# A change to a kernel

A Trainium2 kernel in Tile for eight cores. Each change is traced through the code before it is run; then its result is given, and at the end why.

## The reference

~~~python
import numpy as np
import jax
import jax.numpy as jnp
def _softmax(x, axis=-1):
    return jax.nn.softmax(x, axis=axis)
def _gelu(x):
    return jax.nn.gelu(x, approximate=True)
def _silu(x):
    return jax.nn.silu(x)
def _sigmoid(x):
    return jax.nn.sigmoid(x)
def _layernorm(x, axis=-1, eps=1e-5):
    m = jnp.mean(x, axis=axis, keepdims=True)
    v = jnp.var(x, axis=axis, keepdims=True)
    return (x - m) / jnp.sqrt(v + eps)
def _scatter_add(tgt, idx, src, axis=0):
    return tgt.at[idx].add(src)
def _segment_sum(src, seg, n):
    return jax.ops.segment_sum(src, seg, n)
kernel_name = 'mk_adj_resnorm_d2_adj_64_15752b'
def setup_float32(seed: int = 0):
    np.random.seed(seed)
    _w = jnp.asarray
    def _rec_inputs():
        import jax
        import jax.numpy as jnp
        _gk = jax.random.key(0)
        x = -0.0005207 + 1.001 * jax.random.normal(jax.random.fold_in(_gk, 1), (16, 1024, 64), jnp.float32)
        _w = (1.0 + jnp.arange(1024, dtype=jnp.float32)) ** -0.5
        _w = _w / _w.mean()
        _pij = jnp.clip(0.015625 * _w[:, None] * _w[None, :], 0.0, 1.0)
        _a = jax.random.uniform(jax.random.fold_in(_gk, 2), (1024, 1024)) < _pij
        _a = jnp.logical_or(_a, jnp.swapaxes(_a, -1, -2))
        _a = jnp.logical_or(_a, jnp.eye(1024, dtype=bool))
        _af = _a.astype(jnp.float32)
        _af = _af * jax.random.uniform(jax.random.fold_in(_gk, 3), (1024, 1024), jnp.float32, 0.05, 1)
        adj = _af
        return x, adj
    x, adj = _rec_inputs()
    def _L0_gnn_setup():
        import jax, jax.numpy as jnp
        import numpy as np
        B, N, C_IN, C_OUT = (16, 2048, 64, 64)
        key = jax.random.key(0)
        ks = jax.random.split(key, 7)
        scale = 1.0 / np.sqrt(C_IN)
        return {'x': jax.random.normal(ks[0], (B, N, C_IN), dtype=jnp.float32), 'adj': jax.random.uniform(ks[1], (N, N), dtype=jnp.float32), 'Wq': jax.random.normal(ks[2], (C_OUT, C_IN), dtype=jnp.float32) * scale, 'bq': jax.random.normal(ks[3], (C_OUT,), dtype=jnp.float32) * scale, 'Wk': jax.random.normal(ks[4], (C_OUT, C_IN), dtype=jnp.float32) * scale, 'bk': jax.random.normal(ks[5], (C_OUT,), dtype=jnp.float32) * scale, 'Wv': jax.random.normal(ks[6], (C_OUT, C_IN), dtype=jnp.float32) * scale}
    _L0_gnn_all = _L0_gnn_setup()
    _L0_gnn_in = {k: v for k, v in _L0_gnn_all.items() if k in ('Wq', 'bq', 'Wk', 'bk', 'Wv', )}
    del _L0_gnn_all
    def _L1_gnn_setup():
        import jax, jax.numpy as jnp
        import numpy as np
        B, N, IN_SIZE, K, OUT = (32, 2048, 64, 2, 64)
        NUM_MATRICES = 2 * K + 1
        key = jax.random.key(0)
        k1, k2, k3, k4 = jax.random.split(key, 4)
        inputs_and_state = jax.random.normal(k1, (B, N, IN_SIZE), dtype=jnp.float32)
        support0 = jax.random.uniform(k2, (N, N), dtype=jnp.float32) / N
        support1 = jax.random.uniform(k3, (N, N), dtype=jnp.float32) / N
        fan_in, fan_out = (IN_SIZE * NUM_MATRICES, OUT)
        std = 1.414 * np.sqrt(2.0 / (fan_in + fan_out))
        weight = jax.random.normal(k4, (fan_in, fan_out), dtype=jnp.float32) * std
        bias = jnp.zeros((OUT,), dtype=jnp.float32)
        return {'inputs_and_state': inputs_and_state, 'support0': support0, 'support1': support1, 'weight': weight, 'bias': bias}
    _L1_gnn_all = _L1_gnn_setup()
    _L1_gnn_in = {k: v for k, v in _L1_gnn_all.items() if k in ('weight', 'bias', )}
    del _L1_gnn_all
    return {
        "x": x,
        "adj": adj,
        "L0_gnn_Wq": _L0_gnn_in["Wq"],
        "L0_gnn_bq": _L0_gnn_in["bq"],
        "L0_gnn_Wk": _L0_gnn_in["Wk"],
        "L0_gnn_bk": _L0_gnn_in["bk"],
        "L0_gnn_Wv": _L0_gnn_in["Wv"],
        "L1_gnn_weight": _L1_gnn_in["weight"],
        "L1_gnn_bias": _L1_gnn_in["bias"],
    }
def reference_float32(x, adj, L0_gnn_Wq, L0_gnn_bq, L0_gnn_Wk, L0_gnn_bk, L0_gnn_Wv, L1_gnn_weight, L1_gnn_bias):
    import jax
    import jax.numpy as jnp
    def _L0_gnn_ref(x, adj, Wq, bq, Wk, bk, Wv):
        import jax, jax.numpy as jnp
        import numpy as np
        B, N, C_IN, C_OUT = (16, 2048, 64, 64)
        Q = jnp.einsum('bnc,oc->bno', x, Wq) + bq
        K = jnp.einsum('bnc,oc->bno', x, Wk) + bk
        V = jnp.einsum('bnc,oc->bno', x, Wv)
        score = jnp.einsum('bnc,bmc->bnm', Q, K)
        score = jax.nn.softmax(score, axis=1)
        score = jnp.einsum('bnm,mc->bnc', score, adj)
        out = jnp.einsum('bnm,bmc->bnc', score, V)
        return out
    def _L1_gnn_ref(inputs_and_state, support0, support1, weight, bias):
        import jax, jax.numpy as jnp
        import numpy as np
        B, N, IN_SIZE, K, OUT = (32, 2048, 64, 2, 64)
        NUM_MATRICES = 2 * K + 1
        x0 = inputs_and_state
        x_stack = [x0]
        for support in (support0, support1):
            x1 = jnp.einsum('ij,bjk->bik', support, x0)
            x_stack.append(x1)
            x_prev, x_curr = (x0, x1)
            for _ in range(2, K + 1):
                x2 = 2.0 * jnp.einsum('ij,bjk->bik', support, x_curr) - x_prev
                x_stack.append(x2)
                x_prev, x_curr = (x_curr, x2)
        x_cat = jnp.concatenate(x_stack, axis=-1)
        out = jnp.einsum('bnf,fo->bno', x_cat, weight) + bias
        return out
    x = _layernorm(x + _L0_gnn_ref(x, adj, L0_gnn_Wq, L0_gnn_bq, L0_gnn_Wk, L0_gnn_bk, L0_gnn_Wv), axis=-1)
    x = _layernorm(x + _L1_gnn_ref(x, adj, adj, L1_gnn_weight, L1_gnn_bias), axis=-1)
    return x
def setup_inputs():
    return {k: jnp.asarray(v).astype(jnp.bfloat16) for k, v in setup_float32(0).items()}
def reference(**inputs):
    out = reference_float32(**{k: v.astype(jnp.float32) for k, v in inputs.items()})
    return jax.tree.map(lambda v: v.astype(jnp.bfloat16), out)
~~~

## The kernel

This version passes the check below.

~~~python
from concourse import mybir
import concourse.bass as bass
from concourse.masks import make_identity
F32 = mybir.dt.float32
BF = mybir.dt.bfloat16
ACT = mybir.ActivationFunctionType
ALU = mybir.AluOpType
AX = mybir.AxisListType
def input_shard_spec():
    return {"x": (("core_a", "core_b", "hbm"), None, None)}
def kernel(tc, ins, outs):
    nc = tc.nc
    E = mybir.EngineType
    with (
        tc.tile_pool(name="const", bufs=1) as cp,
        tc.tile_pool(name="data", bufs=1) as dp,
        tc.tile_pool(name="small", bufs=2) as sp,
        tc.tile_pool(name="psS", bufs=2, space=bass.MemoryType.PSUM) as psS,
        tc.tile_pool(name="psA", bufs=1, space=bass.MemoryType.PSUM) as psA,
        tc.tile_pool(name="psM", bufs=3, space=bass.MemoryType.PSUM) as psM,
    ):
        adjT = dp.tile([128, 8, 8, 128], BF, name="adjT")
        every = [dp.tile([128, 8, 512], BF, name=f"every{b}") for b in range(2)]
        with (
            tc.collective(replica_groups=[list(range(8))], shared_outs=[adjT[:], every[0][:], every[1][:]], sems=3) as cc,
            tc.manual_schedule(engines={E.PE, E.DVE, E.Activation}),
        ):
            body(tc, ins, outs, cc, cp, dp, sp, psS, psA, psM, adjT, every)
def body(tc, ins, outs, cc, cp, dp, sp, psS, psA, psM, adjT, every):
    nc = tc.nc
    x, adj = ins["x"], ins["adj"]
    wq, wk, bk, wv = (ins["L0_gnn_" + k] for k in ("Wq", "Wk", "bk", "Wv"))
    w1, b1 = ins["L1_gnn_weight"], ins["L1_gnn_bias"]
    out = outs[0]
    ident = cp.tile([128, 128], BF, name="ident")
    make_identity(nc, ident[:])
    x_sb = dp.tile([128, 2, 8, 64], BF, name="x_sb")
    wqk = cp.tile([64, 3, 64], BF, name="wqk")
    bk_sb = cp.tile([64, 1], BF, name="bk_sb")
    w1_sb = cp.tile([128, 5, 64], BF, name="w1_sb")
    bias_bc = cp.tile([128, 64], BF, name="bias_bc")
    adj_sb = dp.tile([128, 1024], BF, name="adj_sb")
    xv = x.rearrange("b (p t) c -> p b t c", t=8)
    nc.sync.dma_start(out=x_sb[:, 0], in_=xv[:, 0])
    nc.scalar.dma_start(out=wqk[:, 0, :], in_=wq[:, :])
    nc.scalar.dma_start(out=wqk[:, 1, :], in_=wk[:, :])
    nc.sync.dma_start(out=bk_sb[:, 0:1], in_=bk[:].rearrange("(p f) -> p f", f=1))
    pid = nc.sync.partition_id()
    nc.sync.dma_start(out=adj_sb[:], in_=adj.rearrange("(p t) m -> p t m", t=8)[:, bass.ds(pid, 1), :].rearrange("p t m -> p (t m)"))
    nc.sync.dma_start(out=wqk[:, 2, :], in_=wv[:, :])
    nc.sync.dma_start(out=x_sb[:, 1], in_=xv[:, 1])
    nc.scalar.preload_act_table_set("natural_log_exp_and_others")
    w1v = w1.rearrange("(k c) o -> c k o", c=64)
    nc.gpsimd.dma_start(out=w1_sb[0:64], in_=w1v)
    nc.gpsimd.dma_start(out=w1_sb[64:128], in_=w1v)
    nc.gpsimd.dma_start(out=bias_bc[:], in_=b1[:].rearrange("(f c) -> f c", f=1).broadcast_to([128, 64]))
    cen = cp.tile([128, 128], BF, name="cen")
    nc.vector.memset(cen[:], 0.0)
    nc.vector.memset(cen[0:64, 0:64], -1.0 / 64)
    nc.vector.memset(cen[64:128, 64:128], -1.0 / 64)
    onesblk = cp.tile([128, 2], BF, name="onesblk")
    nc.vector.memset(onesblk[:], 0.0)
    nc.vector.memset(onesblk[0:64, 0:1], 1.0 / 64)
    nc.vector.memset(onesblk[64:128, 1:2], 1.0 / 64)
    eps = cp.tile([128, 1], F32, name="eps")
    nc.vector.memset(eps[:], 1e-5)
    wvblk = cp.tile([128, 128], BF, name="wvblk")
    nc.vector.memset(wvblk[:], 0.0)
    w3blk = cp.tile([128, 3, 128], BF, name="w3blk")
    nc.vector.memset(w3blk[:], 0.0)
    nc.vector.tensor_add(cen[:], cen[:], ident[:])
    at = cp.tile([128, 128], BF, name="at")
    dvec = cp.tile([128, 1], F32, name="dvec")
    xt = [dp.tile([128, 512], BF, name=f"xt{b}") for b in range(2)]
    gt = [dp.tile([128, 1024], BF, name=f"gt{b}") for b in range(2)]
    v_sb = dp.tile([128, 8, 2, 64], BF, name="v_sb")
    negm = cp.tile([128, 2, 8], F32, name="negm")
    ssum = cp.tile([128, 2, 8], F32, name="ssum")
    rsum = cp.tile([128, 2, 8], F32, name="rsum")
    Ex = dp.tile([128, 2, 8, 1024], BF, name="Ex")
    us = dp.tile([128, 2, 8, 64], BF, name="us")
    u1 = dp.tile([128, 8, 64], F32, name="u1")
    def transpose_x(b):
        pst = psM.tile([128, 4, 128], BF, name="mm")
        for i in range(4):
            nc.tensor.transpose(pst[:, i, :], x_sb[:, b, 2 * i : 2 * i + 2, :].rearrange("p h c -> p (h c)"), ident[:])
        nc.vector.tensor_copy(xt[b][:], pst[:].rearrange("a t p -> a (t p)"))
    def g_proj(b):
        for h in range(2):
            psg = psM.tile([128, 512], F32, name="mm")
            nc.tensor.matmul(psg[:], lhsT=at[64 * h : 64 * h + 64, :], rhs=xt[b][64 * h : 64 * h + 64, :], start=True, stop=True)
            if h == 0 and b == 0:
                nc.vector.tensor_scalar(gt[b][:, 0:512], psg[:], dvec[:, 0:1], None, op0=ALU.add)
            else:
                nc.scalar.activation(gt[b][:, 512 * h : 512 * h + 512], psg[:], ACT.Identity, bias=dvec[:, 0:1])
    def v_proj(b):
        psv = psM.tile([128, 8, 64], F32, name="mm")
        for i in range(4):
            nc.tensor.matmul(psv[:, 2 * i : 2 * i + 2], lhsT=xt[b][:, 128 * i : 128 * i + 128], rhs=wvblk[:], start=True, stop=True, skip_group_check=True)
        nc.scalar.copy(v_sb[:, :, b], psv[:])
    S = {}
    def s_mm(b, t):
        S[b, t] = ps = psS.tile([128, 1024], F32, name="S")
        col = 512 * (t % 2) + 128 * (t // 2)
        for h in range(2):
            hs = slice(64 * h, 64 * h + 64)
            nc.tensor.matmul(ps[:, 512 * h : 512 * h + 512], lhsT=gt[b][hs, col : col + 128], rhs=xt[b][hs, :], start=True, stop=True)
    def s_max(b, t):
        nc.vector.tensor_reduce(negm[:, b, t : t + 1], S[b, t][:], axis=AX.X, op=ALU.max, negate=True)
    def s_exp(b, t):
        nc.scalar.activation(Ex[:, b, t, :], S[b, t][:], ACT.Exp, bias=negm[:, b, t : t + 1], accum_out=ssum[:, b, t : t + 1])
    def score(b, t):
        s_mm(b, t)
        s_max(b, t)
        s_exp(b, t)
    transpose_x(0)
    psw = psM.tile([128, 512], F32, name="mm")
    for h in range(2):
        hs = slice(64 * h, 64 * h + 64)
        nc.tensor.matmul(psw[hs, 0:128], lhsT=wqk[:, 1], rhs=wqk[:, 0].unsqueeze(1).broadcast_to([64, 2, 64]), start=True, stop=True, skip_group_check=True)
    nc.scalar.copy(at[:], psw[:, 0:128])
    for h in range(2):
        hs = slice(64 * h, 64 * h + 64)
        nc.tensor.matmul(psw[hs, 192:193], lhsT=wqk[:, 0], rhs=bk_sb[:], start=True, stop=True, skip_group_check=True)
    nc.vector.tensor_copy(dvec[:], psw[:, 192:193])
    g_proj(0)
    s_mm(0, 0)
    s_max(0, 0)
    s_exp(0, 0)
    s_mm(0, 1)
    pt = psM.tile([128, 8, 128], BF, name="mm")
    for tm in range(8):
        nc.tensor.transpose(pt[:, tm, :], adj_sb[:, tm::8], ident[:])
    slot = dp.tile([128, 1024], BF, name="slot")
    nc.vector.tensor_copy(slot[:], pt[:].rearrange("m t n -> m (t n)"))
    inc = cc.remote_dma_broadcast_einops(adjT[:].rearrange("m r t n -> m r (t n)"), slot[:], remote_sem=cc.sems[0], repeat="R p f -> S p R f")
    cc.wait_inc(cc.sems[0], inc, acquire=[adjT[:]])
    s_max(0, 1)
    s_exp(0, 1)
    score(0, 2)
    transpose_x(1)
    score(0, 3)
    psw2 = psM.tile([128, 512], F32, name="mm")
    for h in range(2):
        hs = slice(64 * h, 64 * h + 64)
        nc.tensor.matmul(psw2[hs, 0:64], lhsT=wqk[:, 2], rhs=cen[0:64, 0:64], start=True, stop=True, skip_group_check=True)
        nc.vector.tensor_copy(wvblk[hs, hs], psw2[hs, 0:64])
    g_proj(1)
    score(0, 4)
    v_proj(0)
    v_proj(1)
    score(0, 5)
    w3 = cp.tile([128, 3, 64], F32, name="w3")
    w24 = cp.tile([128, 64], F32, name="w24")
    nc.gpsimd.tensor_add(w24[:], w1_sb[:, 2], w1_sb[:, 4])
    nc.gpsimd.tensor_add(w3[:, 0], w24[:], w24[:])
    nc.gpsimd.tensor_add(w3[:, 1], w1_sb[:, 1], w1_sb[:, 3])
    nc.gpsimd.tensor_sub(w3[:, 2], w1_sb[:, 0], w24[:])
    for h in range(2):
        hs = slice(64 * h, 64 * h + 64)
        nc.gpsimd.tensor_add(w3[hs, 2], w3[hs, 2], ident[hs, hs])
    w3m = cp.tile([128, 4], F32, name="w3m")
    nc.vector.tensor_reduce(w3m[:, 0:3], w3[:], axis=AX.X, op=ALU.add)
    nc.vector.tensor_reduce(w3m[:, 3:4], bias_bc[:], axis=AX.X, op=ALU.add)
    nc.vector.tensor_scalar_mul(w3m[:], w3m[:], 1.0 / 64)
    for k in range(3):
        for h in range(2):
            hs = slice(64 * h, 64 * h + 64)
            nc.gpsimd.tensor_scalar(w3blk[hs, k, hs], w3[hs, k], w3m[hs, k : k + 1], None, op0=ALU.subtract)
    bias_c = cp.tile([128, 64], F32, name="bias_c")
    nc.gpsimd.tensor_scalar(bias_c[:], bias_bc[:], w3m[:, 3:4], None, op0=ALU.subtract)
    ob = [dp.tile([128, 8, 64], BF, name=f"o{b}") for b in range(2)]
    acc = [None, None]
    def u_proj(half):
        pu = psM.tile([128, 4, 2, 64], F32, name="mm")
        for k in range(4):
            for tm in range(8):
                nc.tensor.matmul(pu[:, k], lhsT=adjT[:, 4 * half + k, tm, :], rhs=v_sb[:, tm], start=tm == 0, stop=tm == 7, skip_group_check=True)
        ts = slice(4 * half, 4 * half + 4)
        nc.vector.tensor_tensor(us[:, 0, ts], pu[:, :, 0], rsum[:, 0, ts].unsqueeze(2).broadcast_to([128, 4, 64]), op=ALU.mult)
        nc.scalar.copy(u1[:, ts], pu[:, :, 1])
    def attend_mm(b, t):
        if t == 0:
            acc[b] = psA.tile([128, 512], F32, name="acc")
            nc.tensor.matmul(acc[b][:], lhsT=cen[:], rhs=xt[b][:], start=True, stop=False, skip_group_check=True)
        for h in range(2):
            nc.tensor.matmul(acc[b][64 * h : 64 * h + 64, :], lhsT=us[:, b, t], rhs=Ex[:, b, t, 512 * h : 512 * h + 512], start=False, stop=t == 7, skip_group_check=True)
    def tail(b):
        a = acc[b]
        yc = sp.tile([128, 512], BF, name="yc")
        sq = sp.tile([128, 512], BF, name="sq")
        nc.vector.tensor_copy(yc[:], a[:])
        nc.scalar.activation(sq[:], a[:], ACT.Square)
        yield
        psv = psM.tile([128, 8], F32, name="mm")
        for i in range(4):
            nc.tensor.matmul(psv[:, 2 * i : 2 * i + 2], lhsT=sq[:, 128 * i : 128 * i + 128], rhs=onesblk[:], start=True, stop=True, skip_group_check=True)
        lnv = sp.tile([128, 8], F32, name="lnv")
        rstd = sp.tile([128, 8], F32, name="rstd")
        nc.scalar.activation(lnv[:], psv[:], ACT.Ln, bias=eps[:, 0:1])
        nc.scalar.activation(rstd[:], lnv[:], ACT.Exp, scale=-0.5)
        rb = rstd[:].unsqueeze(2).broadcast_to([128, 8, 64])
        zs = []
        for k in range(3):
            pz = psM.tile([128, 8, 64], F32, name="mm")
            for i in range(4):
                nc.tensor.matmul(pz[:, 2 * i : 2 * i + 2], lhsT=yc[:, 128 * i : 128 * i + 128], rhs=w3blk[:, k], start=True, stop=True, skip_group_check=True)
            z = sp.tile([128, 8, 64], BF if k == 0 else F32, name=f"z{k}")
            nc.vector.tensor_tensor(z[:], pz[:], rb, op=ALU.mult)
            zs.append(z)
            yield
        z2, z1, z0f = zs
        z0 = sp.tile([128, 8, 64], BF, name="z0b")
        nc.gpsimd.tensor_tensor(z0[:], z0f[:], bias_c[:].unsqueeze(1).broadcast_to([128, 8, 64]), op=ALU.add)
        a_sb = sp.tile([128, 8, 64], BF, name="a_sb")
        for g in range(2):
            pa = psM.tile([128, 4, 64], F32, name="mm")
            for k in range(4):
                for tm in range(8):
                    nc.tensor.matmul(pa[:, k], lhsT=adjT[:, 4 * g + k, tm, :], rhs=z2[:, tm], start=tm == 0, stop=tm == 7, skip_group_check=True)
            nc.vector.tensor_tensor(a_sb[:, 4 * g : 4 * g + 4], pa[:], z1[:, 4 * g : 4 * g + 4], op=ALU.add)
            yield
        for g in range(2):
            py = psM.tile([128, 4, 64], F32, name="mm")
            nc.tensor.matmul(py[:], lhsT=ident[:], rhs=z0[:, 4 * g : 4 * g + 4], start=True, stop=False, skip_group_check=True)
            for k in range(4):
                for tm in range(8):
                    nc.tensor.matmul(py[:, k], lhsT=adjT[:, 4 * g + k, tm, :], rhs=a_sb[:, tm], start=False, stop=tm == 7, skip_group_check=True)
            sq2 = sp.tile([128, 4, 64], F32, name="sq2")
            nc.scalar.activation(sq2[:], py[:], ACT.Square)
            ss = sp.tile([128, 4], F32, name="ss")
            nc.vector.tensor_reduce(ss[:], sq2[:], axis=AX.X, op=ALU.add)
            ln2 = sp.tile([128, 4], F32, name="ln2")
            rs2 = sp.tile([128, 4], F32, name="rs2")
            nc.scalar.activation(ln2[:], ss[:], ACT.Ln, bias=eps[:, 0:1], scale=1.0 / 64)
            nc.scalar.activation(rs2[:], ln2[:], ACT.Exp, scale=-0.5)
            nc.vector.tensor_tensor(ob[b][:, 4 * g : 4 * g + 4], py[:], rs2[:].unsqueeze(2).broadcast_to([128, 4, 64]), op=ALU.mult)
            send(b, g)
            yield
    ov = out.rearrange("(r b) (p t) c -> b p r (t c)", b=2, t=8)
    def send(b, g):
        if g == 0:
            return
        inc = cc.remote_dma_broadcast_einops(every[b][:], ob[b][:].rearrange("p t c -> p (t c)"), remote_sem=cc.sems[1 + b], repeat="R p f -> S p R f")
        cc.wait_inc(cc.sems[1 + b], inc, acquire=[every[b][:]])
    score(0, 6)
    score(0, 7)
    score(1, 0)
    nc.vector.reciprocal(rsum[:, 0], ssum[:, 0])
    score(1, 1)
    u_proj(0)
    score(1, 2)
    u_proj(1)
    for t in range(4):
        attend_mm(0, t)
    score(1, 3)
    for t in range(4, 8):
        attend_mm(0, t)
    t0 = tail(0)
    next(t0)
    score(1, 4)
    next(t0)
    next(t0)
    score(1, 5)
    next(t0)
    next(t0)
    score(1, 6)
    next(t0)
    next(t0)
    score(1, 7)
    for t in range(7):
        if t % 2 == 0:
            nc.vector.reciprocal(rsum[:, 1, t : t + 2], ssum[:, 1, t : t + 2]) if t < 6 else nc.vector.reciprocal(rsum[:, 1, 6:7], ssum[:, 1, 6:7])
        nc.gpsimd.tensor_scalar(us[:, 1, t], u1[:, t], rsum[:, 1, t : t + 1], None, op0=ALU.mult)
        attend_mm(1, t)
    nc.vector.reciprocal(rsum[:, 1, 7:8], ssum[:, 1, 7:8])
    nc.vector.tensor_scalar(us[:, 1, 7], u1[:, 7], rsum[:, 1, 7:8], None, op0=ALU.mult)
    attend_mm(1, 7)
    for _ in t0:
        pass
    for _ in tail(1):
        pass
    for b in range(2):
        nc.sync.dma_start(out=ov[b][:, 0:4], in_=every[b][:, 0:4])
        nc.scalar.dma_start(out=ov[b][:, 4:8], in_=every[b][:, 4:8])
~~~

## The check

Each version is built for the chip and then run in the instruction-level simulator with its race detector on. The run must end, and the outputs must be finite and agree with the reference within bounds. A version can fail by a data race, a semaphore race, a deadlock, NaN or inf, wrong values, a read of memory that it has not written, or a refusal by the build. The simulator fills memory that was never written with NaN and refuses most reads of bytes that still belong to an earlier tile. Tile gives a tile its slot at its first write; tiles of one tag take their slots in the order in which the code first writes them, while other ready work may be reordered; a deadlock over slots is found when the kernel is built. The race detector takes semaphore waits and drains, with what follows from them, as order. Queue order serves between TensorE's matmuls and transposes, except in the row-tile case below; on another engine it does not order a compute instruction's write after an earlier compute instruction's read, whatever the distance. It also counts as data races, when nothing orders them, two engines on one PSUM bank and 32-partition quadrant, reads included; two matmuls from different row tiles of one tiling mode into one bank and quadrant; and two Pool instructions in which different Q7 cores both read or both write the same 16 partitions, the cores being counted from each operand's start partition. A wait on an engine's compute instruction covers its earlier compute instructions. Most reads of SBUF or PSUM bytes last written under another tensor's name are refused, padding included.

## Change 1, to the kernel above

~~~diff
--- before.py
+++ after.py
@@ -15,9 +15,8 @@
         tc.tile_pool(name="const", bufs=1) as cp,
         tc.tile_pool(name="data", bufs=1) as dp,
         tc.tile_pool(name="small", bufs=2) as sp,
-        tc.tile_pool(name="psS", bufs=2, space=bass.MemoryType.PSUM) as psS,
-        tc.tile_pool(name="psA", bufs=1, space=bass.MemoryType.PSUM) as psA,
-        tc.tile_pool(name="psM", bufs=3, space=bass.MemoryType.PSUM) as psM,
+        tc.tile_pool(name="psS", bufs=3, space=bass.MemoryType.PSUM) as psS,
+        tc.tile_pool(name="psM", bufs=1, space=bass.MemoryType.PSUM) as psM,
     ):
         adjT = dp.tile([128, 8, 8, 128], BF, name="adjT")
         every = [dp.tile([128, 8, 512], BF, name=f"every{b}") for b in range(2)]
@@ -25,8 +24,8 @@
             tc.collective(replica_groups=[list(range(8))], shared_outs=[adjT[:], every[0][:], every[1][:]], sems=3) as cc,
             tc.manual_schedule(engines={E.PE, E.DVE, E.Activation}),
         ):
-            body(tc, ins, outs, cc, cp, dp, sp, psS, psA, psM, adjT, every)
-def body(tc, ins, outs, cc, cp, dp, sp, psS, psA, psM, adjT, every):
+            body(tc, ins, outs, cc, cp, dp, sp, psS, psM, adjT, every)
+def body(tc, ins, outs, cc, cp, dp, sp, psS, psM, adjT, every):
     nc = tc.nc
     x, adj = ins["x"], ins["adj"]
     wq, wk, bk, wv = (ins["L0_gnn_" + k] for k in ("Wq", "Wk", "bk", "Wv"))
@@ -44,11 +43,11 @@
     nc.sync.dma_start(out=x_sb[:, 0], in_=xv[:, 0])
     nc.scalar.dma_start(out=wqk[:, 0, :], in_=wq[:, :])
     nc.scalar.dma_start(out=wqk[:, 1, :], in_=wk[:, :])
-    nc.sync.dma_start(out=bk_sb[:, 0:1], in_=bk[:].rearrange("(p f) -> p f", f=1))
+    nc.scalar.dma_start(out=bk_sb[:, 0:1], in_=bk[:].rearrange("(p f) -> p f", f=1))
     pid = nc.sync.partition_id()
     nc.sync.dma_start(out=adj_sb[:], in_=adj.rearrange("(p t) m -> p t m", t=8)[:, bass.ds(pid, 1), :].rearrange("p t m -> p (t m)"))
+    nc.sync.dma_start(out=x_sb[:, 1], in_=xv[:, 1])
     nc.sync.dma_start(out=wqk[:, 2, :], in_=wv[:, :])
-    nc.sync.dma_start(out=x_sb[:, 1], in_=xv[:, 1])
     nc.scalar.preload_act_table_set("natural_log_exp_and_others")
     w1v = w1.rearrange("(k c) o -> c k o", c=64)
     nc.gpsimd.dma_start(out=w1_sb[0:64], in_=w1v)
@@ -58,6 +57,10 @@
     nc.vector.memset(cen[:], 0.0)
     nc.vector.memset(cen[0:64, 0:64], -1.0 / 64)
     nc.vector.memset(cen[64:128, 64:128], -1.0 / 64)
+    ones2 = cp.tile([128, 128], BF, name="ones2")
+    nc.vector.memset(ones2[:], 0.0)
+    nc.vector.memset(ones2[0:64, 0:64], 1.0 / 64)
+    nc.vector.memset(ones2[64:128, 64:128], 1.0 / 64)
     onesblk = cp.tile([128, 2], BF, name="onesblk")
     nc.vector.memset(onesblk[:], 0.0)
     nc.vector.memset(onesblk[0:64, 0:1], 1.0 / 64)
@@ -74,82 +77,73 @@
     xt = [dp.tile([128, 512], BF, name=f"xt{b}") for b in range(2)]
     gt = [dp.tile([128, 1024], BF, name=f"gt{b}") for b in range(2)]
     v_sb = dp.tile([128, 8, 2, 64], BF, name="v_sb")
-    negm = cp.tile([128, 2, 8], F32, name="negm")
-    ssum = cp.tile([128, 2, 8], F32, name="ssum")
-    rsum = cp.tile([128, 2, 8], F32, name="rsum")
-    Ex = dp.tile([128, 2, 8, 1024], BF, name="Ex")
-    us = dp.tile([128, 2, 8, 64], BF, name="us")
+    negm = cp.tile([128, 16], F32, name="negm")
+    ssum = cp.tile([128, 16], F32, name="ssum")
+    rsum = cp.tile([128, 16], F32, name="rsum")
+    Ex = dp.tile([128, 16, 1024], BF, name="Ex")
+    us = dp.tile([128, 16, 64], BF, name="us")
     u1 = dp.tile([128, 8, 64], F32, name="u1")
-    def transpose_x(b):
-        pst = psM.tile([128, 4, 128], BF, name="mm")
+    slot = dp.tile([128, 1024], BF, name="slot")
+    P = {}
+    def bank(tag, dtype=F32, shape=(128, 512)):
+        return psM.tile(list(shape), dtype, name=tag)
+    def transpose_x(b, tag):
+        pst = P["xt"] = bank(tag, BF, (128, 4, 128))
         for i in range(4):
             nc.tensor.transpose(pst[:, i, :], x_sb[:, b, 2 * i : 2 * i + 2, :].rearrange("p h c -> p (h c)"), ident[:])
-        nc.vector.tensor_copy(xt[b][:], pst[:].rearrange("a t p -> a (t p)"))
-    def g_proj(b):
-        for h in range(2):
-            psg = psM.tile([128, 512], F32, name="mm")
-            nc.tensor.matmul(psg[:], lhsT=at[64 * h : 64 * h + 64, :], rhs=xt[b][64 * h : 64 * h + 64, :], start=True, stop=True)
-            if h == 0 and b == 0:
-                nc.vector.tensor_scalar(gt[b][:, 0:512], psg[:], dvec[:, 0:1], None, op0=ALU.add)
-            else:
-                nc.scalar.activation(gt[b][:, 512 * h : 512 * h + 512], psg[:], ACT.Identity, bias=dvec[:, 0:1])
-    def v_proj(b):
-        psv = psM.tile([128, 8, 64], F32, name="mm")
+    def xt_out(b):
+        nc.vector.tensor_copy(xt[b][:], P["xt"][:].rearrange("a t p -> a (t p)"))
+    def g_mm(b, h, psg):
+        nc.tensor.matmul(psg, lhsT=at[64 * h : 64 * h + 64, :], rhs=xt[b][64 * h : 64 * h + 64, :], start=True, stop=True)
+    def g_out_act(b, lo, hi, src):
+        nc.scalar.activation(gt[b][:, lo:hi], src, ACT.Identity, bias=dvec[:, 0:1])
+    def g_out_dve(b, lo, hi, src):
+        nc.vector.tensor_scalar(gt[b][:, lo:hi], src, dvec[:, 0:1], None, op0=ALU.add)
+    def v_mm(b, tag):
+        psv = P["v"] = bank(tag)
         for i in range(4):
-            nc.tensor.matmul(psv[:, 2 * i : 2 * i + 2], lhsT=xt[b][:, 128 * i : 128 * i + 128], rhs=wvblk[:], start=True, stop=True, skip_group_check=True)
-        nc.scalar.copy(v_sb[:, :, b], psv[:])
+            nc.tensor.matmul(psv[:, 128 * i : 128 * i + 128], lhsT=xt[b][:, 128 * i : 128 * i + 128], rhs=wvblk[:], start=True, stop=True, skip_group_check=True)
     S = {}
-    def s_mm(b, t):
-        S[b, t] = ps = psS.tile([128, 1024], F32, name="S")
+    def s_mm(k):
+        b, t = divmod(k, 8)
+        S[k] = ps = psS.tile([128, 1024], F32, name="S")
         col = 512 * (t % 2) + 128 * (t // 2)
         for h in range(2):
             hs = slice(64 * h, 64 * h + 64)
             nc.tensor.matmul(ps[:, 512 * h : 512 * h + 512], lhsT=gt[b][hs, col : col + 128], rhs=xt[b][hs, :], start=True, stop=True)
-    def s_max(b, t):
-        nc.vector.tensor_reduce(negm[:, b, t : t + 1], S[b, t][:], axis=AX.X, op=ALU.max, negate=True)
-    def s_exp(b, t):
-        nc.scalar.activation(Ex[:, b, t, :], S[b, t][:], ACT.Exp, bias=negm[:, b, t : t + 1], accum_out=ssum[:, b, t : t + 1])
-    def score(b, t):
-        s_mm(b, t)
-        s_max(b, t)
-        s_exp(b, t)
-    transpose_x(0)
-    psw = psM.tile([128, 512], F32, name="mm")
+    def s_max(k):
+        nc.vector.tensor_reduce(negm[:, k : k + 1], S[k][:], axis=AX.X, op=ALU.max, negate=True)
+    def s_exp(k):
+        nc.scalar.activation(Ex[:, k, :], S[k][:], ACT.Exp, bias=negm[:, k : k + 1], accum_out=ssum[:, k : k + 1])
+    transpose_x(0, "mm")
+    xt_out(0)
+    psw = bank("acc")
     for h in range(2):
         hs = slice(64 * h, 64 * h + 64)
         nc.tensor.matmul(psw[hs, 0:128], lhsT=wqk[:, 1], rhs=wqk[:, 0].unsqueeze(1).broadcast_to([64, 2, 64]), start=True, stop=True, skip_group_check=True)
     nc.scalar.copy(at[:], psw[:, 0:128])
+    psg = psS.tile([128, 1024], F32, name="S")
+    g_mm(0, 0, psg[:, 0:512])
+    g_mm(0, 1, psg[:, 512:1024])
     for h in range(2):
         hs = slice(64 * h, 64 * h + 64)
         nc.tensor.matmul(psw[hs, 192:193], lhsT=wqk[:, 0], rhs=bk_sb[:], start=True, stop=True, skip_group_check=True)
     nc.vector.tensor_copy(dvec[:], psw[:, 192:193])
-    g_proj(0)
-    s_mm(0, 0)
-    s_max(0, 0)
-    s_exp(0, 0)
-    s_mm(0, 1)
-    pt = psM.tile([128, 8, 128], BF, name="mm")
+    g_out_dve(0, 0, 256, psg[:, 0:256])
+    g_out_act(0, 512, 768, psg[:, 512:768])
+    g_out_dve(0, 256, 512, psg[:, 256:512])
+    g_out_act(0, 768, 1024, psg[:, 768:1024])
+    s_mm(0)
+    pt = bank("mm", BF, (128, 8, 128))
     for tm in range(8):
         nc.tensor.transpose(pt[:, tm, :], adj_sb[:, tm::8], ident[:])
-    slot = dp.tile([128, 1024], BF, name="slot")
-    nc.vector.tensor_copy(slot[:], pt[:].rearrange("m t n -> m (t n)"))
+    s_mm(1)
+    nc.scalar.copy(slot[:], pt[:].rearrange("m t n -> m (t n)"))
     inc = cc.remote_dma_broadcast_einops(adjT[:].rearrange("m r t n -> m r (t n)"), slot[:], remote_sem=cc.sems[0], repeat="R p f -> S p R f")
     cc.wait_inc(cc.sems[0], inc, acquire=[adjT[:]])
-    s_max(0, 1)
-    s_exp(0, 1)
-    score(0, 2)
-    transpose_x(1)
-    score(0, 3)
-    psw2 = psM.tile([128, 512], F32, name="mm")
-    for h in range(2):
-        hs = slice(64 * h, 64 * h + 64)
-        nc.tensor.matmul(psw2[hs, 0:64], lhsT=wqk[:, 2], rhs=cen[0:64, 0:64], start=True, stop=True, skip_group_check=True)
-        nc.vector.tensor_copy(wvblk[hs, hs], psw2[hs, 0:64])
-    g_proj(1)
-    score(0, 4)
-    v_proj(0)
-    v_proj(1)
-    score(0, 5)
+    s_max(0)
+    s_exp(0)
+    s_mm(2)
     w3 = cp.tile([128, 3, 64], F32, name="w3")
     w24 = cp.tile([128, 64], F32, name="w24")
     nc.gpsimd.tensor_add(w24[:], w1_sb[:, 2], w1_sb[:, 4])
@@ -160,126 +154,203 @@
         hs = slice(64 * h, 64 * h + 64)
         nc.gpsimd.tensor_add(w3[hs, 2], w3[hs, 2], ident[hs, hs])
     w3m = cp.tile([128, 4], F32, name="w3m")
-    nc.vector.tensor_reduce(w3m[:, 0:3], w3[:], axis=AX.X, op=ALU.add)
-    nc.vector.tensor_reduce(w3m[:, 3:4], bias_bc[:], axis=AX.X, op=ALU.add)
-    nc.vector.tensor_scalar_mul(w3m[:], w3m[:], 1.0 / 64)
-    for k in range(3):
+    bias_c = cp.tile([128, 64], BF, name="bias_c")
+    def w3_means():
+        nc.vector.tensor_reduce(w3m[:, 0:3], w3[:], axis=AX.X, op=ALU.add)
+        nc.vector.tensor_reduce(w3m[:, 3:4], bias_bc[:], axis=AX.X, op=ALU.add)
+        nc.vector.tensor_scalar_mul(w3m[:], w3m[:], 1.0 / 64)
+        for k in range(3):
+            for h in range(2):
+                hs = slice(64 * h, 64 * h + 64)
+                nc.gpsimd.tensor_scalar(w3blk[hs, k, hs], w3[hs, k], w3m[hs, k : k + 1], None, op0=ALU.subtract)
+        nc.gpsimd.tensor_scalar(bias_c[:], bias_bc[:], w3m[:, 3:4], None, op0=ALU.subtract)
+    ob = [dp.tile([128, 8, 64], BF, name=f"o{b}") for b in range(2)]
+    biasb = bias_c[:].unsqueeze(1).broadcast_to([128, 8, 64])
+    def w3_mm(dst, lhs, k, start):
+        for i in range(4):
+            nc.tensor.matmul(dst[:, 128 * i : 128 * i + 128], lhsT=lhs[:, 128 * i : 128 * i + 128], rhs=w3blk[:, k], start=start, stop=False, skip_group_check=True)
+    def wv_mm():
+        psw2 = P["wv"] = bank("mm")
         for h in range(2):
             hs = slice(64 * h, 64 * h + 64)
-            nc.gpsimd.tensor_scalar(w3blk[hs, k, hs], w3[hs, k], w3m[hs, k : k + 1], None, op0=ALU.subtract)
-    bias_c = cp.tile([128, 64], F32, name="bias_c")
-    nc.gpsimd.tensor_scalar(bias_c[:], bias_bc[:], w3m[:, 3:4], None, op0=ALU.subtract)
-    ob = [dp.tile([128, 8, 64], BF, name=f"o{b}") for b in range(2)]
-    acc = [None, None]
-    def u_proj(half):
-        pu = psM.tile([128, 4, 2, 64], F32, name="mm")
-        for k in range(4):
+            nc.tensor.matmul(psw2[hs, 0:64], lhsT=wqk[:, 2], rhs=cen[0:64, 0:64], start=True, stop=True, skip_group_check=True)
+    def wv_out():
+        for h in range(2):
+            hs = slice(64 * h, 64 * h + 64)
+            nc.scalar.copy(wvblk[hs, hs], P["wv"][hs, 0:64])
+    def u_mm(q, tag):
+        if q % 2 == 0:
+            P["u"] = bank(tag, F32, (128, 4, 2, 64))
+        for k in range(2):
             for tm in range(8):
-                nc.tensor.matmul(pu[:, k], lhsT=adjT[:, 4 * half + k, tm, :], rhs=v_sb[:, tm], start=tm == 0, stop=tm == 7, skip_group_check=True)
+                nc.tensor.matmul(P["u"][:, 2 * (q % 2) + k], lhsT=adjT[:, 2 * q + k, tm, :], rhs=v_sb[:, tm], start=tm == 0, stop=tm == 7, skip_group_check=True)
+    def u_out_dve(half):
         ts = slice(4 * half, 4 * half + 4)
-        nc.vector.tensor_tensor(us[:, 0, ts], pu[:, :, 0], rsum[:, 0, ts].unsqueeze(2).broadcast_to([128, 4, 64]), op=ALU.mult)
-        nc.scalar.copy(u1[:, ts], pu[:, :, 1])
-    def attend_mm(b, t):
-        if t == 0:
-            acc[b] = psA.tile([128, 512], F32, name="acc")
-            nc.tensor.matmul(acc[b][:], lhsT=cen[:], rhs=xt[b][:], start=True, stop=False, skip_group_check=True)
+        nc.vector.tensor_tensor(us[:, ts], P["u"][:, :, 0], rsum[:, ts].unsqueeze(2).broadcast_to([128, 4, 64]), op=ALU.mult)
+    def u_out_act(half):
+        nc.scalar.copy(u1[:, 4 * half : 4 * half + 4], P["u"][:, :, 1])
+    def res_mm(b, acc):
+        nc.tensor.matmul(acc, lhsT=cen[:], rhs=xt[b][:], start=True, stop=False, skip_group_check=True)
+    def av_mm(k, acc):
         for h in range(2):
-            nc.tensor.matmul(acc[b][64 * h : 64 * h + 64, :], lhsT=us[:, b, t], rhs=Ex[:, b, t, 512 * h : 512 * h + 512], start=False, stop=t == 7, skip_group_check=True)
-    def tail(b):
-        a = acc[b]
-        yc = sp.tile([128, 512], BF, name="yc")
-        sq = sp.tile([128, 512], BF, name="sq")
-        nc.vector.tensor_copy(yc[:], a[:])
-        nc.scalar.activation(sq[:], a[:], ACT.Square)
-        yield
-        psv = psM.tile([128, 8], F32, name="mm")
-        for i in range(4):
-            nc.tensor.matmul(psv[:, 2 * i : 2 * i + 2], lhsT=sq[:, 128 * i : 128 * i + 128], rhs=onesblk[:], start=True, stop=True, skip_group_check=True)
-        lnv = sp.tile([128, 8], F32, name="lnv")
-        rstd = sp.tile([128, 8], F32, name="rstd")
-        nc.scalar.activation(lnv[:], psv[:], ACT.Ln, bias=eps[:, 0:1])
-        nc.scalar.activation(rstd[:], lnv[:], ACT.Exp, scale=-0.5)
-        rb = rstd[:].unsqueeze(2).broadcast_to([128, 8, 64])
-        zs = []
-        for k in range(3):
-            pz = psM.tile([128, 8, 64], F32, name="mm")
-            for i in range(4):
-                nc.tensor.matmul(pz[:, 2 * i : 2 * i + 2], lhsT=yc[:, 128 * i : 128 * i + 128], rhs=w3blk[:, k], start=True, stop=True, skip_group_check=True)
-            z = sp.tile([128, 8, 64], BF if k == 0 else F32, name=f"z{k}")
-            nc.vector.tensor_tensor(z[:], pz[:], rb, op=ALU.mult)
-            zs.append(z)
-            yield
-        z2, z1, z0f = zs
-        z0 = sp.tile([128, 8, 64], BF, name="z0b")
-        nc.gpsimd.tensor_tensor(z0[:], z0f[:], bias_c[:].unsqueeze(1).broadcast_to([128, 8, 64]), op=ALU.add)
-        a_sb = sp.tile([128, 8, 64], BF, name="a_sb")
-        for g in range(2):
-            pa = psM.tile([128, 4, 64], F32, name="mm")
-            for k in range(4):
-                for tm in range(8):
-                    nc.tensor.matmul(pa[:, k], lhsT=adjT[:, 4 * g + k, tm, :], rhs=z2[:, tm], start=tm == 0, stop=tm == 7, skip_group_check=True)
-            nc.vector.tensor_tensor(a_sb[:, 4 * g : 4 * g + 4], pa[:], z1[:, 4 * g : 4 * g + 4], op=ALU.add)
-            yield
-        for g in range(2):
-            py = psM.tile([128, 4, 64], F32, name="mm")
-            nc.tensor.matmul(py[:], lhsT=ident[:], rhs=z0[:, 4 * g : 4 * g + 4], start=True, stop=False, skip_group_check=True)
-            for k in range(4):
-                for tm in range(8):
-                    nc.tensor.matmul(py[:, k], lhsT=adjT[:, 4 * g + k, tm, :], rhs=a_sb[:, tm], start=False, stop=tm == 7, skip_group_check=True)
-            sq2 = sp.tile([128, 4, 64], F32, name="sq2")
-            nc.scalar.activation(sq2[:], py[:], ACT.Square)
-            ss = sp.tile([128, 4], F32, name="ss")
-            nc.vector.tensor_reduce(ss[:], sq2[:], axis=AX.X, op=ALU.add)
-            ln2 = sp.tile([128, 4], F32, name="ln2")
-            rs2 = sp.tile([128, 4], F32, name="rs2")
-            nc.scalar.activation(ln2[:], ss[:], ACT.Ln, bias=eps[:, 0:1], scale=1.0 / 64)
-            nc.scalar.activation(rs2[:], ln2[:], ACT.Exp, scale=-0.5)
-            nc.vector.tensor_tensor(ob[b][:, 4 * g : 4 * g + 4], py[:], rs2[:].unsqueeze(2).broadcast_to([128, 4, 64]), op=ALU.mult)
-            send(b, g)
-            yield
+            nc.tensor.matmul(acc[64 * h : 64 * h + 64, :], lhsT=us[:, k], rhs=Ex[:, k, 512 * h : 512 * h + 512], start=False, stop=k % 8 == 7, skip_group_check=True)
+    def recip(lo, hi):
+        nc.vector.reciprocal(rsum[:, lo:hi], ssum[:, lo:hi])
+    def us_pool(k):
+        nc.gpsimd.tensor_scalar(us[:, k], u1[:, k - 8], rsum[:, k : k + 1], None, op0=ALU.mult)
+    def hop(dst, rhs, tms, tns, start=False):
+        for k, tn in enumerate(tns):
+            for tm in tms:
+                nc.tensor.matmul(dst[:, 64 * tn : 64 * tn + 64], lhsT=adjT[:, tn, tm, :], rhs=rhs[:, tm], start=start and tm == 0, stop=tm == 7, skip_group_check=True)
+    def ln2(b, py, g):
+        gs = slice(4 * g, 4 * g + 4)
+        pv = py.rearrange("p (t c) -> p t c", c=64)[:, gs]
+        sq2 = sp.tile([128, 4, 64], F32, name="sq2")
+        ss = sp.tile([128, 4], F32, name="ss")
+        l2 = sp.tile([128, 4], F32, name="l2")
+        rs2 = sp.tile([128, 4], F32, name="rs2")
+        nc.scalar.activation(sq2[:], pv, ACT.Square)
+        nc.vector.tensor_reduce(ss[:], sq2[:], axis=AX.X, op=ALU.add)
+        nc.scalar.activation(l2[:], ss[:], ACT.Ln, bias=eps[:, 0:1], scale=1.0 / 64)
+        nc.scalar.activation(rs2[:], l2[:], ACT.Exp, scale=-0.5)
+        nc.vector.tensor_tensor(ob[b][:, gs], pv, rs2[:].unsqueeze(2).broadcast_to([128, 4, 64]), op=ALU.mult)
+        send(b, g)
     ov = out.rearrange("(r b) (p t) c -> b p r (t c)", b=2, t=8)
     def send(b, g):
         if g == 0:
             return
         inc = cc.remote_dma_broadcast_einops(every[b][:], ob[b][:].rearrange("p t c -> p (t c)"), remote_sem=cc.sems[1 + b], repeat="R p f -> S p R f")
         cc.wait_inc(cc.sems[1 + b], inc, acquire=[every[b][:]])
-    score(0, 6)
-    score(0, 7)
-    score(1, 0)
-    nc.vector.reciprocal(rsum[:, 0], ssum[:, 0])
-    score(1, 1)
-    u_proj(0)
-    score(1, 2)
-    u_proj(1)
-    for t in range(4):
-        attend_mm(0, t)
-    score(1, 3)
-    for t in range(4, 8):
-        attend_mm(0, t)
-    t0 = tail(0)
-    next(t0)
-    score(1, 4)
-    next(t0)
-    next(t0)
-    score(1, 5)
-    next(t0)
-    next(t0)
-    score(1, 6)
-    next(t0)
-    next(t0)
-    score(1, 7)
-    for t in range(7):
-        if t % 2 == 0:
-            nc.vector.reciprocal(rsum[:, 1, t : t + 2], ssum[:, 1, t : t + 2]) if t < 6 else nc.vector.reciprocal(rsum[:, 1, 6:7], ssum[:, 1, 6:7])
-        nc.gpsimd.tensor_scalar(us[:, 1, t], u1[:, t], rsum[:, 1, t : t + 1], None, op0=ALU.mult)
-        attend_mm(1, t)
-    nc.vector.reciprocal(rsum[:, 1, 7:8], ssum[:, 1, 7:8])
-    nc.vector.tensor_scalar(us[:, 1, 7], u1[:, 7], rsum[:, 1, 7:8], None, op0=ALU.mult)
-    attend_mm(1, 7)
-    for _ in t0:
-        pass
-    for _ in tail(1):
-        pass
+    sq0 = dp.tile([128, 512], BF, name="sq0")
+    lv0 = dp.tile([128, 512], F32, name="lv0")
+    rs0 = dp.tile([128, 512], F32, name="rs0")
+    xn0 = dp.tile([128, 512], BF, name="xn0")
+    z20 = dp.tile([128, 8, 64], BF, name="z20")
+    a0 = dp.tile([128, 8, 64], BF, name="a0")
+    def av0(lo, hi):
+        if lo == 0:
+            P["acc0"] = bank("acc")
+            res_mm(0, P["acc0"][:])
+        for k in range(lo, hi):
+            av_mm(k, P["acc0"])
+    def var0_mm():
+        P["var0"] = bank("mm")
+        nc.tensor.matmul(P["var0"][:], lhsT=ones2[:], rhs=sq0[:], start=True, stop=True)
+    def rstd0_act():
+        nc.scalar.activation(lv0[:], P["var0"][:], ACT.Ln, bias=eps[:, 0:1])
+        nc.scalar.activation(rs0[:], lv0[:], ACT.Exp, scale=-0.5)
+    def z20_mm():
+        P["z20"] = bank("mm")
+        w3_mm(P["z20"], xn0, 0, True)
+    def a0_mm(part):
+        if part == 0:
+            P["a0"] = bank("acc")
+            w3_mm(P["a0"], xn0, 1, True)
+        hop(P["a0"], z20, range(8), range(4 * part, 4 * part + 4))
+    def y0_mm(part):
+        if part == 0:
+            P["y0"] = bank("mm")
+            nc.tensor.matmul(P["y0"][:], lhsT=ident[:], rhs=biasb, start=True, stop=False, skip_group_check=True)
+            w3_mm(P["y0"], xn0, 2, False)
+        hop(P["y0"], a0, range(8), range(4 * part, 4 * part + 4))
+    A0 = lambda: a0[:].rearrange("p t c -> p (t c)")
+    nop = lambda: None
+    fill = {
+        0: (lambda: transpose_x(1, "acc"), nop, lambda: xt_out(1)),
+        1: (wv_mm, wv_out, nop),
+        2: (lambda: (P.__setitem__("g", bank("mm")), g_mm(1, 0, P["g"][:])), lambda: g_out_act(1, 0, 512, P["g"][:]), nop),
+        3: (lambda: (P.__setitem__("g", bank("acc")), g_mm(1, 1, P["g"][:])), lambda: g_out_act(1, 512, 1024, P["g"][:]), nop),
+        4: (lambda: v_mm(0, "mm"), lambda: nc.scalar.copy(v_sb[:, :, 0], P["v"][:].rearrange("p (t c) -> p t c", c=64)), w3_means),
+        5: (lambda: v_mm(1, "acc"), lambda: nc.scalar.copy(v_sb[:, :, 1], P["v"][:].rearrange("p (t c) -> p t c", c=64)), nop),
+        6: (lambda: u_mm(0, "mm"), nop, nop),
+        7: (lambda: u_mm(1, "mm"), nop, nop),
+        8: (lambda: u_mm(2, "acc"), nop, lambda: recip(0, 8)),
+        9: (lambda: u_mm(3, "acc"), lambda: u_out_act(1), lambda: u_out_dve(1)),
+        10: (lambda: av0(0, 4), nop, nop),
+        11: (lambda: av0(4, 8), lambda: nc.scalar.activation(sq0[:], P["acc0"][:], ACT.Square), nop),
+        12: (var0_mm, rstd0_act, lambda: nc.vector.tensor_tensor(xn0[:], P["acc0"][:], rs0[:], op=ALU.mult)),
+        13: (z20_mm, lambda: nc.scalar.copy(z20[:].rearrange("p t c -> p (t c)"), P["z20"][:]), lambda: recip(8, 12)),
+        14: (lambda: a0_mm(0), nop, nop),
+        15: (lambda: a0_mm(1), nop, nop),
+    }
+    for k in range(16):
+        pe, act, dve = fill[k]
+        if k == 8:
+            Pu = P["u"]
+        pe()
+        act()
+        if k == 8:
+            save, P["u"] = P["u"], Pu
+            u_out_act(0)
+        if k + 3 < 16:
+            s_mm(k + 3)
+        if k + 1 < 16:
+            s_max(k + 1)
+        dve()
+        if k == 8:
+            u_out_dve(0)
+            P["u"] = save
+        if k == 13:
+            for j in range(8, 12):
+                us_pool(j)
+        if k + 1 < 16:
+            s_exp(k + 1)
+    nc.vector.tensor_copy(A0(), P["a0"][:])
+    recip(12, 15)
+    for j in range(12, 15):
+        us_pool(j)
+    acc1 = psS.tile([128, 1024], F32, name="S")[:, 0:512]
+    res_mm(1, acc1)
+    for k in range(8, 15):
+        av_mm(k, acc1)
+    recip(15, 16)
+    nc.vector.tensor_scalar(us[:, 15], u1[:, 7], rsum[:, 15:16], None, op0=ALU.mult)
+    av_mm(15, acc1)
+    y0_mm(0)
+    yc = sp.tile([128, 512], BF, name="yc")
+    sq = sp.tile([128, 512], BF, name="sq")
+    nc.vector.tensor_copy(yc[:], acc1)
+    nc.scalar.activation(sq[:], acc1, ACT.Square)
+    zps = psS.tile([128, 1024], F32, name="S")
+    z01 = psS.tile([128, 1024], F32, name="S")
+    psv = zps[:, 512:520]
+    for i in range(4):
+        nc.tensor.matmul(psv[:, 2 * i : 2 * i + 2], lhsT=sq[:, 128 * i : 128 * i + 128], rhs=onesblk[:], start=True, stop=True, skip_group_check=True)
+    w3_mm(zps, yc, 0, True)
+    w3_mm(z01, yc, 1, True)
+    w3_mm(z01[:, 512:1024], yc, 2, True)
+    y0_mm(1)
+    lnv = sp.tile([128, 8], F32, name="lnv")
+    rstd = sp.tile([128, 8], F32, name="rstd")
+    nc.scalar.activation(lnv[:], psv, ACT.Ln, bias=eps[:, 0:1])
+    nc.scalar.activation(rstd[:], lnv[:], ACT.Exp, scale=-0.5)
+    z2 = dp.tile([128, 8, 64], BF, name="z2")
+    z1 = dp.tile([128, 8, 64], F32, name="z1")
+    z0 = dp.tile([128, 8, 64], BF, name="z0")
+    def z_out(dst, src, lo, hi):
+        nc.vector.tensor_tensor(dst[:, lo:hi], src.rearrange("p (t c) -> p t c", c=64)[:, lo:hi], rstd[:, lo:hi].unsqueeze(2).broadcast_to([128, hi - lo, 64]), op=ALU.mult)
+    z_out(z2, zps[:, 0:512], 0, 4)
+    z_out(z2, zps[:, 0:512], 4, 8)
+    pa = bank("acc")
+    hop(pa, z2, range(4), range(8), True)
+    ln2(0, P["y0"][:], 0)
+    z_out(z1, z01[:, 0:512], 0, 8)
+    hop(pa, z2, range(4, 8), range(4))
+    ln2(0, P["y0"][:], 1)
+    z_out(z0, z01[:, 512:1024], 0, 8)
+    a1 = dp.tile([128, 8, 64], BF, name="a1")
+    pav = pa[:].rearrange("p (t c) -> p t c", c=64)
+    nc.vector.tensor_tensor(a1[:, 0:4], pav[:, 0:4], z1[:, 0:4], op=ALU.add)
+    hop(pa, z2, range(4, 8), range(4, 8))
+    nc.vector.tensor_tensor(a1[:, 4:8], pav[:, 4:8], z1[:, 4:8], op=ALU.add)
+    py = psS.tile([128, 1024], F32, name="S")
+    nc.tensor.matmul(py[:, 0:512], lhsT=ident[:], rhs=biasb, start=True, stop=False, skip_group_check=True)
+    nc.tensor.matmul(py[:, 0:512], lhsT=ident[:], rhs=z0[:], start=False, stop=False, skip_group_check=True)
+    hop(py, a1, range(4), range(8))
+    hop(py, a1, range(4, 8), range(4))
+    ln2(1, py[:, 0:512], 0)
+    hop(py, a1, range(4, 8), range(4, 8))
+    ln2(1, py[:, 0:512], 1)
     for b in range(2):
         nc.sync.dma_start(out=ov[b][:, 0:4], in_=every[b][:, 0:4])
-        nc.scalar.dma_start(out=ov[b][:, 4:8], in_=every[b][:, 4:8])
+        (nc.gpsimd if b == 0 else nc.scalar).dma_start(out=ov[b][:, 4:8], in_=every[b][:, 4:8])
~~~

### Trace

1. The diff in order.
 - Pools: `psS` goes to 3 bufs of [128,1024] F32, `psA` is dropped, `psM` has bufs=1 with tags "mm" and "acc".
 - DMAs: `bk_sb` moves to scalar; `x_sb[:,1]` and `wqk[:,2]` swap places.
 - New `ones2`; `negm/ssum/rsum/Ex/us` are indexed 0..15; `slot` is allocated earlier.
 - Helpers are split into PE, ACT and DVE parts; `psg` uses an "S" tile; `pt` is evacuated by ACT.
 - `w3_means` is deferred; `bias_c` becomes BF.
 - New helpers `w3_mm`, `hop`, `ln2`, `av0`, `var0_mm`, `a0_mm`, `y0_mm`, and a `fill` table over k=0..15.
 - New tail for batch 1: `acc1`, `zps`, `z01`, `pa`, `py`.
 - The last output DMA for b=0 moves to gpsimd.

2. PSUM space. "S" takes 4096 bytes, two banks, times 3 = 6 banks. "mm" and "acc" hold at most 2048 bytes each (`pt` is 8×128 bf16 = 2048), one bank each. The total is 8 of 8. It fits.

3. Does the "S" rotation deadlock? The order of first writes is psg, S0, S1, S2, ..., S15, acc1, zps, z01, py. S2 needs psg released; its four readers `g_out_*` precede it. In trip k=0, `s_mm(3)` needs S0's reader `s_exp(0)`, issued before the loop. In trip 7, `s_mm(10)` needs `s_exp(7)`, issued at the end of trip 6. In trip 12, `s_mm(15)` needs `s_exp(12)`, from trip 11. `acc1` follows S13, `zps` S14, `z01` S15; all three exps are issued by trip 14. `py` follows `acc1`, whose readers `yc` and `sq` come before it. No cycle.

4. Does "mm"/"acc" deadlock with one buffer? "mm": xt0, pt, wv (k=1), g (2), v (4), u (6-7), var0 (12), z20 (13), y0. Their readers are `xt_out(0)`, the slot copy, `wv_out`, the `g_out_act` of k=2, the v copy of k=4, `u_out_act(0)`/`u_out_dve(0)` at k=8, the Ln at k=12 and the z20 copy at k=13; each is issued before the next allocation. "acc": psw, xt1 (0), g (3), v (5), u (8-9), acc0 (10-12), a0 (14-15), pa. `xn0` at k=12 releases acc0; the DVE copy after the loop releases a0 before pa. The Pu/save swap at k=8 makes the half-0 evacuation read the "mm" tile and restores the "acc" tile for `u_mm(3)`. Closed.

5. Row tiles and bank conflicts. `g_mm(0,0)` (rows 0-63) and `g_mm(0,1)` (rows 64-127) write psg columns 0:512 and 512:1024, two different banks. DVE reads the first and ACT the second. `s_mm` has the same split. On tag reuse, the wait on the earlier tile's readers separates PE writes. `zps[:,0:512]` and `psv = zps[:,512:520]` lie in different banks. Within one tile, same-bank pairs such as the Square and the reduce chain of `ln2` are serialised by dependency tracking. No race is visible.

6. Writers before readers. `xn0` is written at k=12 and read at 13; `us[:,8..11]` by Pool at k=13; `rsum` 8..11 by `recip(8,12)` in the same trip after `s_exp(11)`; `bias_c` and `w3blk` at k=4. The rhs `biasb` is bf16 with 8×64 = 512 columns, against a bf16 `ident`. All legal and written.

7. Batch 0 attention: `res_mm` starts the full bank over all 128 partitions and 512 columns, so every bit is set; `av_mm` with start=False adds. `var0_mm` with `ones2` gives the broadcast variance, as `onesblk` did. Sound.

8. Are the accumulation flags of `a0_mm` sound? `w3_mm(P["a0"], xn0, 1, True)` runs four matmuls with `start=start`, on columns 0:128, 128:256, 256:384 and 384:512 of one bank. The Trainium skill's PSUM page states that a first_mm matmul clears the written bits of the whole 2 KiB bank on the quadrants it writes, keeping data. Trip i=0 sets the bits of 0:128; i=1 clears the bank and sets 128:256; i=3 leaves only 384:512 set. Then `hop(P["a0"], z20, range(8), ...)` has `start` defaulting to False. At tn=0, tm=0 the bits of columns 0:64 are clear, so the product overwrites the `xn0·W` term; tm=1..7 add. The same holds for tn=1..5. At tn=6 and 7 (columns 384:512) the bits are set and the term survives. So a0 lacks its z1 part on six of eight token tiles. The values stay finite.

9. Is `y0_mm` the same? There `ident` with `biasb` starts the whole bank once, and `w3_mm(P["y0"], xn0, 2, False)` and `hop` add. Correct in itself, but its input a0 is wrong.

10. Now `pa` of batch 1. `hop(pa, z2, range(4), range(8), True)` uses `start=start and tm == 0`, so each tn starts afresh. tn=0: tm=0 starts, tm=1..3 add into columns 0:64. tn=1, tm=0 clears the whole bank's bits, those of 0:64 included. After tn=7 only 448:512 are set. Later `hop(pa, z2, range(4, 8), range(4))` comes with start False: at tn=0, tm=4 finds clear bits and overwrites the sum of tm=0..3. The same befalls tn=1..6; only tn=7 keeps all eight terms. Half of the contraction disappears for seven of eight tiles. No later line restores it.

11. Is the error visible? a1 is about half of A·z2 plus z1, and `hop(py, a1, ...)` multiplies by A again. The second-order term dominates the output because the row norms of adj exceed one, and layernorm does not cancel a changed direction. Batch 0 also loses a term of order one over most rows. The old code finished each column group before the next start, and so was not exposed.

12. `py` itself: `ident` with `biasb` starts the full bank, then z0 and the hops add without start. Sound. Unclosed groups (`stop=False` in `w3_mm` for z20, zps, z01) do no harm to the data: the Trainium skill's PSUM page says last_mm has no observable effect, and the calls carry `skip_group_check=True`.

13. Weighing: slots, races and operands all close in steps 2 to 7. The lost partial sums of steps 8 and 10 happen on every schedule, since TensorE writes land in issue order. They produce finite but wrong outputs in both batches, the larger error in batch 1. The forecast is wrong values.

Verdict before the run: it gives wrong values (chance of passing: 5 in 100).

### Result

The version gave wrong values.

~~~text
AssertionError: relative error 1.864036e-01 > 2e-2
assert 0.18640359716654917 < 0.02
~~~

## Trying a fix

Steps 8 and 10 found it: repeated bank-clearing starts in `P["a0"]` and `pa` fit the relative error 1.864036e-01 against 2e-2. Each bank needs one start, on its first matmul. Mending `w3_mm` and `hop` covers both; the other `w3_mm` banks receive no later addition.

~~~diff
--- before.py
+++ after.py
@@ -169,5 +169,5 @@
     def w3_mm(dst, lhs, k, start):
         for i in range(4):
-            nc.tensor.matmul(dst[:, 128 * i : 128 * i + 128], lhsT=lhs[:, 128 * i : 128 * i + 128], rhs=w3blk[:, k], start=start, stop=False, skip_group_check=True)
+            nc.tensor.matmul(dst[:, 128 * i : 128 * i + 128], lhsT=lhs[:, 128 * i : 128 * i + 128], rhs=w3blk[:, k], start=start and i == 0, stop=False, skip_group_check=True)
     def wv_mm():
         psw2 = P["wv"] = bank("mm")
@@ -202,5 +202,5 @@
         for k, tn in enumerate(tns):
             for tm in tms:
-                nc.tensor.matmul(dst[:, 64 * tn : 64 * tn + 64], lhsT=adjT[:, tn, tm, :], rhs=rhs[:, tm], start=start and tm == 0, stop=tm == 7, skip_group_check=True)
+                nc.tensor.matmul(dst[:, 64 * tn : 64 * tn + 64], lhsT=adjT[:, tn, tm, :], rhs=rhs[:, tm], start=start and k == 0 and tm == 0, stop=tm == 7, skip_group_check=True)
     def ln2(b, py, g):
         gs = slice(4 * g, 4 * g + 4)
~~~

The first matmul clears the bank on all four quadrants. Later column groups find clear bits and overwrite once, then every `hop` adds, so both sums keep all terms. No slot, byte count or semaphore changes. The remaining risks are a refusal of a first write without start over an earlier tile's bytes, and a numerical fault hidden behind the large error; both look small, since the simulator follows the written-bits. Chance of passing: 88 in 100.

The patched version passed the check.

The pass confirms the two start conditions together; neither hunk was tested alone, and the patched version was not run on a chip. It cures the fault, adds no order and gives up nothing of the change. "the other `w3_mm` banks receive no later addition" is false for `P["y0"]`: hops add to it later, but its `w3_mm` has start False. `pa` could also be mended by finishing each column group before the next start.

## Why change 1 failed

The rule is on the Trainium skill's PSUM page: `first_mm` clears written bits over the whole 2 KiB bank on the quadrants written. Before the change, batch 0's `z1` was added by VectorE outside PSUM, and all eight `tm` terms of a column group ended before the next start. One start per bank is an idiom the page lists. A chip would be harmed too: the page reports this loss as measured on trn2, with no error raised.

The trace in hindsight. Steps 8 and 10 decided it, and their counts hold. The patched version, with one start per bank in both helpers, passes; that the slots, banks and operands of steps 2 to 6 are free of trouble is borne out by it, since it keeps them. Step 11's "the row norms of adj exceed one", and step 13's "the larger error in batch 1" after it, were guesses without arithmetic; no run separates the two batches or the two losses. Step 7's "as `onesblk` did" is loose: `onesblk` gives one variance per token and no broadcast over channels, and nothing turns on it. Step 5's pair in `ln2` is loosely named: the reduce reads `sq2` in SBUF, and VectorE reads the bank only in the closing `tensor_tensor`, which follows the Square through `rs2`.

To carry over. When a change lets several column groups of one PSUM bank stay open for later matmuls without start, count the starts on each quadrant of that bank: each one after the first clears the bits of partial sums still to be added to.
